# A change to a kernel

A Trainium2 kernel in raw Bass. Each change is traced through the code before it is run; then its result is given, and at the end why.

## The inputs

The reference program's inputs, by name, type and shape:

~~~text
x: float32 [32, 256, 256]
adj: int32 [32, 256, 256]
L0_gnn_Wq: float32 [256, 256]
L0_gnn_Wk: float32 [256, 256]
L0_gnn_Wv: float32 [256, 256]
L0_gnn_Wo: float32 [256, 256]
L0_ffn_gate_w: float32 [1, 256, 8]
L0_ffn_experts: float32 [8, 256, 256]
L1_gnn_W1: float32 [256, 512]
L1_gnn_att_src1: float32 [4, 128]
L1_gnn_att_dst1: float32 [4, 128]
L1_gnn_b1: float32 [512]
L1_gnn_W2: float32 [512, 256]
L1_gnn_att_src2: float32 [1, 256]
L1_gnn_att_dst2: float32 [1, 256]
L1_gnn_b2: float32 [256]
L1_ffn_expert_weights: float32 [8, 256, 256]
L1_ffn_expert_biases: float32 [8, 256]
L1_ffn_mixer_w: float32 [8, 256]
L1_ffn_mixer_b: float32 [8]
~~~

## The kernel

This version passes the check below. Parts that the changes do not touch are left out, as marked.

~~~python
from contextlib import ExitStack
import concourse.bass as bass
from concourse import mybir
ALU = mybir.AluOpType
ACT = mybir.ActivationFunctionType
AX = mybir.AxisListType
F32 = mybir.dt.float32
I32 = mybir.dt.int32
F16 = mybir.dt.float16
U32 = mybir.dt.uint32
P = 128
MASKED = -1e30
LN_EPS = 1e-5
# ... lines 14 to 19 left out
class Event:
    def __init__(self, sem, n, past=None):
        self.sem, self.n, self.past = sem, n, n if past is None else past
    def now(self, i, k=None):
        return i * self.n + (self.past + (self.n if k is None else k))
    def before(self, i, k=None):
        return i * self.n + (self.past - self.n + (self.n if k is None else k))
    def after_all(self, steps):
        return self.past + self.n * steps
    def go_on(self, steps, n=None):
        return Event(self.sem, n or self.n, self.after_all(steps))
def bass_gnn_ffn_stack(nc, x, adj, adj_t, wq, wk, wv, wo, gate_w, routed_w, w1, att_src1, att_dst1, b1,
                       w2, att_src2, att_dst2, b2, expert_w, expert_b, mixer_w, mixer_b, out):
    B, N, D = x.shape
# ... lines 34 to 38 left out
    NE = gate_w.shape[2]
# ... lines 40 to 42 left out
    STEPS = B // 2
    TT = B * NT
    NTOK = B * N
    TOP = N // NE
    CH = P // NE
    SL = NE * TOP
    ST = SL // P
    QSCALE = float(DK) ** -0.5
    BIG = 2.0 * NTOK
    assert NT == 2 and KD == 2 and HC == 4 and SL == 2 * P and EM == 8 and H1 == 4 and KF == 4
    BM_COLMAX, BM_G0 = 1, 3
    BM_CG = BM_G0 + 4 * SINKHORN_ITERS - 1 + 3
    BM_TOP = BM_CG + 1 + 3 * (TOP // 8) + 1
    BM_SLOT = BM_TOP + 1 + 2 * (TOP // 8) + 5 + 2 * (TOP // 8) + 3
    BM_IDX = BM_SLOT + 1
# ... lines 58 to 66 stand in the diff
    with ExitStack() as ctx:
        stage = ctx
        def sb(name, shape, dt=F32):
            return stage.enter_context(nc.sbuf_tensor(name, shape, dt))
        events = []
        def event(name, n=1):
            events.append(Event(ctx.enter_context(nc.semaphore(name)), n))
            return events[-1]
        def events2(name, n=1):
            return [event(f"{name}_{g}", n) for g in range(2)]
# ... lines 77 to 82 left out
        minus_half = sb("minus_half", [P, NT])
# ... lines 84 to 103 left out
        x_in = pair("x_in", [P, NT, D])
        adj_in = pair("adj_in", [P, NT, N], I32)
        x_keep = pair("x_keep", [P, NT, D])
        stats = pair("stats", [P, NT, 6])
        mv = pair("mv", [P, NT, 2])
        var = pair("var", [P, NT])
        rstd = pair("rstd", [P, NT])
# ... lines 111 to 167 left out
        dest_u = sb("dest_u", [P, ST], U32)
        xg = sb("xg", [P, ST, D])
        zr = sb("zr", [P, ST, D])
# ... lines 171 to 207 left out
        def z_turn(g):
            return big[g][:, 0, :].rearrange("p (t n) -> p t n", n=N)
        bank = [big[1][:, b, :] for b in range(2)]
        def bank2(g):
            return bank[g].rearrange("p (t n) -> p t n", n=N)
# ... lines 213 to 223 left out
        x_loaded, adj_loaded = events2("x_loaded", 16), events2("adj_loaded", 16)
        x_kept, adj_used = events2("x_kept"), events2("adj_used")
        z_ready, z_turned, zT_ready = events2("z_ready", 2), events2("z_turned", 2), events2("zT_ready", 2)
        var_ready, rstd_ready = events2("var_ready", 2), events2("rstd_ready", 2)
        qk_made, v_made, q_kept, k_kept_a, k_kept_v, v_hi_kept, v_lo_kept = (events2(s) for s in (
            "qk_made", "v_made", "q_kept", "k_kept_a", "k_kept_v", "v_hi_kept", "v_lo_kept"))
        scores_made, max_ready, exp_done = (events2(s, 4) for s in ("scores_made", "max_ready", "exp_done"))
# ... lines 231 to 237 stand in the diff
        vec_link = event("vec_link", LINKS_A)
        LINKS_START = 4
        z_ready_m, z_turned_m, zT_ready_m, zT_lo_ready_m, var_ready_m, rstd_ready_m = (
            [Event(e.sem, e.n, e.past + 1) for e in both] for both in (
                z_ready, z_turned, zT_ready, zT_lo_ready, var_ready, rstd_ready))
        vec_link_m = Event(vec_link.sem, LINKS_A, vec_link.past + LINKS_START)
        s_step = sem("s_step")
        s_all = sem("s_all")
        s_all2 = sem("s_all2")
        s_dma2 = sem("s_dma2")
        s_mm = sem("s_mm")
        s_dma = sem("s_dma")
# ... lines 250 to 270 stand in the diff
        masked_ready, relu_done = events2("masked_ready", 3), events2("relu_done", 3)
        gat_made, hpre_ready, hexp_done, h_ready = (events2(s, 2) for s in (
            "gat_made", "hpre_ready", "hexp_done", "h_ready"))
        h_turned, hT_ready = events2("h_turned", 2), events2("hT_ready", 2)
        xl2_made, xl2_kept, wide2_made, wide2_kept = (events2(s) for s in (
            "xl2_made", "xl2_kept", "wide2_made", "wide2_kept"))
        gat2_made, x2_ready = events2("gat2_made"), events2("x2_ready")
        z3_ready, z3_turned, z3_hi_ready, z3_lo_ready = (events2(s) for s in (
            "z3_ready", "z3_turned", "z3_hi_ready", "z3_lo_ready"))
        logits_made, shifted, mexp_done, coef_ready = (events2(s) for s in (
            "logits_made", "shifted", "mexp_done", "coef_ready"))
# ... lines 282 to 288 stand in the diff
        def apart(eng):
            eng.sem_inc(waits_over, 1)
        @block.sync
        def _(sp):
            def load(g, event_x, event_adj, src_x, src_adj):
                sp.dma_start(x_in[g][:, :, :], src_x).then_inc(event_x[g].sem, 16)
                sp.dma_start(adj_in[g][:, :, :], src_adj).then_inc(event_adj[g].sem, 16)
            def load_next(i, kept, normed, at, used, event_x, event_adj, src_x, src_adj):
                for g in range(2):
                    sp.wait_ge(kept[g].sem, kept[g].now(i))
                    apart(sp)
                    sp.wait_ge(normed[g].sem, normed[g].now(at, 1))
                    sp.wait_ge(used[g].sem, used[g].now(i))
# ... lines 302 to 311 stand in the diff
                sp.dma_start(dst[:, :, :], src.rearrange("(c p) n -> p c n", p=P)).then_inc(weights_in, 16)
            sp.dma_start(gw_sb[:, :, :], gate_w[0].rearrange("(c p) n -> p c n", p=P)).then_inc(weights_in, 16)
            load_next(0, x_kept, z_ready, 0, adj_used, x_loaded, adj_loaded,
                      lambda b: tiles(x[b]), lambda b: tiles(adj[b]))
            with sp.Fori(0, STEPS - 2) as i:
                store_x1(i)
                load_next(i + 1, x_kept, z_ready_m, i, adj_used, x_loaded, adj_loaded,
                          lambda b: tiles(x[b]), lambda b: tiles(adj[b]))
            store_x1(STEPS - 2)
            store_x1(STEPS - 1)
            for g in range(2):
                sp.wait_ge(x1_stored[g].sem, x1_stored[g].after_all(STEPS))
                sp.wait_ge(gates_kept[g].sem, gates_kept[g].after_all(STEPS))
            sp.dma_start(ew_sb[:, :, :], expert_w.rearrange("(c p) k n -> p c (k n)", p=P)).then_inc(ew_loaded, 16)
            for c in range(KD):
                sp.dma_start(rw_sb[:, c, :, :], routed_w[:, c * P:c * P + P, :].rearrange("e p n -> p e n"))\
                    .then_inc(rw_loaded, 16)
            for dst, src in ((w1_sb[:, :, :], w1.rearrange("(c p) n -> p c n", p=P)),
# ... lines 330 to 339 left out
                sp.dma_start(dst, src).then_inc(weights2_in, 16)
            sp.wait_ge(zeros_ready, 4)
            sp.dma_start(eb_sb[0:EM, :], expert_b).then_inc(weights2_in, 16)
            sp.wait_ge(s_step, BM_TOP)
            sp.dma_start(cand_v_dram, top[:, :]).then_inc(s_dma2, 16)
            sp.dma_start(cand_i_dram, top_f[:, :]).then_inc(s_dma2, 16)
            sp.wait_ge(s_dma2, 2 * 16)
            sp.dma_start(cand[:, :], cand_v_dram.rearrange("(e c) k -> e (c k)", e=NE)).then_inc(s_dma2, 16)
            sp.dma_start(cand_i[:, :], cand_i_dram.rearrange("(e c) k -> e (c k)", e=NE)).then_inc(s_dma2, 16)
            sp.wait_ge(s_step, BM_SLOT)
            sp.dma_start(slots_dram.rearrange("w e k -> e w k"), slot[:, :, :]).then_inc(s_dma2, 16)
            sp.wait_ge(s_dma2, 5 * 16)
            flat = slots_dram.rearrange("w e k -> w (e k)")
            for w in range(2):
                sp.dma_start(tokg[:, w, :], flat[w].rearrange("(a p) -> p a", p=P),
                             allow_slow_non_contiguous=True).then_inc(s_dma2, 16)
            sp.dma_start(tok_row[:, :], flat[0].partition_broadcast(P)).then_inc(s_dma2, 16)
            def store_out(s):
                for g in range(2):
                    sp.wait_ge(experts_used.sem, experts_used.now(s, 8 * g + 8))
                    apart(sp)
# ... lines 361 to 374 stand in the diff
            for g in range(2):
                sp.wait_ge(out_stored[g].sem, out_stored[g].after_all(STEPS))
        @block.gpsimd
        def _(pool):
            for e in events:
                pool.sem_inc(e.sem, e.n)
            nc.gpsimd.memset(ident[:, :], 0.0).then_inc(s_pool, 1)
            nc.gpsimd.memset(ones[:, :], 1.0).then_inc(s_pool, 1)
            pool.wait_ge(s_pool, 2)
            nc.gpsimd.affine_select(out=ident[:, :], in_=ident[:, :], compare_op=ALU.not_equal, fill=1.0, base=0,
                                    pattern=[[-1, P]], channel_multiplier=1).then_inc(s_pool, 1)
            pool.wait_ge(s_pool, 3)
            nc.gpsimd.iota(chunk_base_i[:, :], pattern=[[TT // CH * P, CH], [0, TOP]], base=0,
                           channel_multiplier=0).then_inc(s_pool, 1)
            nc.gpsimd.iota(spare_i[:, :], pattern=[[P, ST]], base=NTOK, channel_multiplier=1).then_inc(s_pool, 1)
            pool.wait_ge(s_pool, 5)
            nc.gpsimd.tensor_copy(chunk_base[:, :], chunk_base_i[:, :]).then_inc(s_pool, 1)
            nc.gpsimd.tensor_copy(spare[:, :], spare_i[:, :]).then_inc(s_pool, 1)
            nc.gpsimd.memset(minus_half[:, :], -0.5).then_inc(consts_ready, 1)
            pool.wait_ge(consts_ready, 1)
            def inverse_root(i, g, k, ready, done):
                pool.wait_ge(ready[g].sem, ready[g].now(i, k))
                nc.gpsimd.tensor_tensor(rstd[g][:, :], var[g][:, :], minus_half[:, :], ALU.pow)\
                    .then_inc(done[g].sem, 1)
            def masks(i):
                for g in range(2):
                    pool.wait_ge(adj_loaded[g].sem, adj_loaded[g].now(i))
                    pool.wait_ge(o_made[g].sem, o_made[g].before(i))
                    apart(pool)
                    nc.gpsimd.tensor_scalar(mask_nm[g][:, :, :], adj_in[g][:, :, :], 0.0, MASKED,
                                            ALU.is_equal, ALU.mult).then_inc(adj_used[g].sem, 1)
            def keep_x(i):
                for g in range(2):
                    pool.wait_ge(x_loaded[g].sem, x_loaded[g].now(i))
                    pool.wait_ge(x1_ready[g].sem, x1_ready[g].before(i))
                    apart(pool)
                    nc.gpsimd.tensor_copy(x_keep[g][:, :, :], x_in[g][:, :, :]).then_inc(x_kept[g].sem, 1)
# ... lines 412 to 424 left out
            pool.wait_ge(s_step, BM_COLMAX)
            nc.gpsimd.partition_all_reduce(colmax[:, :], col[:, :], P, bass.bass_isa.ReduceOp.max)\
                .then_inc(s_pool, 1)
            pool.wait_ge(ew_scaled, 2)
            nc.gpsimd.tensor_tensor(ew_lo[:, :, :], ew_sb[:, :, :], ew_hi[:, :, :], ALU.subtract)\
                .then_inc(weights2_ready, 1)
            pool.wait_ge(s_step, BM_IDX)
            for g in range(2):
                pool.wait_ge(x1_stored[g].sem, x1_stored[g].after_all(STEPS))
            for a in range(ST):
                nc.gpsimd.indirect_dma_start(out=xg[:, a, :], out_offset=None, in_=x1_dram[0:NTOK, :],
                                             in_offset=bass.IndirectOffsetOnAxis(ap=tok_u[:, a:a + 1], axis=0))\
                    .then_inc(s_dma, 16)
            pool.wait_ge(s_step, BM_EQ)
            for a in range(ST):
                nc.gpsimd.affine_select(out=earlier[:, a, :], in_=same[:, a, :], compare_op=ALU.is_gt, fill=0.0,
                                        base=a * P, pattern=[[-1, SL]], channel_multiplier=1)\
                    .then_inc(s_pool, 1)
            pool.wait_ge(s_step, BM_VAR)
            nc.gpsimd.tensor_tensor(rstd[0][:, :], var[0][:, :], minus_half[:, :], ALU.pow).then_inc(s_pool, 1)
            pool.wait_ge(s_step, BM_NEW)
            for a in range(ST):
# ... lines 447 to 452 stand in the diff
                    pool.wait_ge(masked_ready[g].sem, masked_ready[g].before(s))
                    apart(pool)
                    nc.gpsimd.tensor_scalar(mask_ds[g][:, :, :], adj_in[g][:, :, :], 0.0, MASKED,
                                            ALU.is_le, ALU.mult).then_inc(adj_used2[g].sem, 1)
                    pool.wait_ge(adj_used2[g].sem, adj_used2[g].now(s))
                    apart(pool)
                    nc.gpsimd.affine_select(out=mask_ds[g][:, :, :], in_=mask_ds[g][:, :, :],
                                            compare_op=ALU.not_equal, fill=0.0, base=0,
                                            pattern=[[P, NT], [-1, N]], channel_multiplier=1)\
                        .then_inc(mask_ready2[g].sem, 1)
            def keep_x2(s):
                for g in range(2):
                    pool.wait_ge(x_loaded2[g].sem, x_loaded2[g].now(s))
                    pool.wait_ge(x2_ready[g].sem, x2_ready[g].before(s))
                    apart(pool)
                    nc.gpsimd.tensor_copy(x_keep[g][:, :, :], x_in[g][:, :, :]).then_inc(x_kept2[g].sem, 1)
            def second(s, nxt):
                for k in range(NT):
                    for g in range(2):
                        if k == 0:
# ... lines 473 to 475 left out
                            pool.wait_ge(negmax_ready[g].sem, negmax_ready[g].before(s))
                        else:
                            pool.wait_ge(negmax_ready[g].sem, negmax_ready[g].now(s, k))
                        nc.gpsimd.tensor_tensor(wide_masked[g][:, :, :], wide[g][:, :, :],
                                                mask_ds[g][:, k, :].unsqueeze(1).broadcast_to([P, H1, N]), ALU.add)\
# ... lines 481 to 489 stand in the diff
                    nc.gpsimd.tensor_tensor(wide_masked[g][:, 0:NT, :],
                                            wide[g][:, 0, :].unsqueeze(1).broadcast_to([P, NT, N]),
                                            mask_ds[g][:, :, :], ALU.add).then_inc(masked_ready[g].sem, 1)
# ... lines 493 to 501 stand in the diff
            second(STEPS - 1, None)
        @block.scalar
        def _(act):
# ... lines 505 to 528 left out
            def first(i, nxt):
# ... lines 530 to 549 left out
                k2 = 1 if nxt is None else 2
# ... lines 551 to 582 left out
            def turned_z2(s, g):
                act.wait_ge(z_turned2[g].sem, z_turned2[g].now(s))
                nc.scalar.activation(zT_hi[g][:, :, :], turn2(g), ACT.Copy, scale=SPLIT)\
                    .then_inc(zT_ready2[g].sem, 1)
            def second(s, e, nxt):
# ... lines 588 to 648 left out
                def keep_xl2(g):
# ... lines 650 to 654 left out
                    nc.scalar.copy(wide[g][:, 0, :], work[g][:, 0:N]).then_inc(wide2_kept[g].sem, 1)
# ... lines 656 to 678 left out
        def _(pe):
# ... lines 680 to 690 left out
            pe.wait_ge(s_pool, 3)
            def turn_z(g, made, dst, ready, i, k):
                pe.wait_ge(ready[g].sem, ready[g].now(i, k))
# ... lines 694 to 701 left out
            def queries_keys(g, ready, i):
                pe.wait_ge(ready[g].sem, ready[g].now(i, 1))
# ... lines 704 to 713 left out
            def first(i, nxt):
# ... lines 715 to 740 left out
                def values(k):
                    g, u = k % 2, k // 2
                    t, c = u // KD, u % KD
                    if u == 0:
                        pe.wait_ge(gates_kept[g].sem, gates_kept[g].before(i))
# ... lines 746 to 786 left out
                k2 = 1 if nxt is None else 2
# ... lines 788 to 793 left out
                for g in range(2):
                    pe.wait_ge(zT_lo_ready_m[g].sem, zT_lo_ready_m[g].now(i, k2))
# ... lines 796 to 810 left out
            for n in range(SINKHORN_ITERS):
                pe.wait_ge(s_step, BM_G0 + 4 * n + 1)
                nc.tensor.matmul(big[0][:, 0, 0:NE], ones[:, :], col[:, :], start=True, stop=True).then_inc(s_mm, 1)
            pe.wait_ge(s_step, BM_CG)
# ... lines 815 to 817 left out
            pe.wait_ge(s_step, BM_Z)
            transposes(work2(0), zr).then_inc(s_mm, 1)
# ... lines 820 to 826 left out
            pe.wait_ge(s_step, BM_Y)
            for a in range(ST):
                ins = product(work[0][:, a * D:a * D + D], lambda c: same[:, c, a * P:a * P + P],
                              lambda c: yr[:, c, :], ST)
# ... lines 831 to 833 left out
            pe.wait_ge(s_step, BM_NEW)
            def experts(e, m):
# ... lines 836 to 841 left out
                for w, zt in ((ew_hi, z3_hi), (ew_hi, z3_lo), (ew_lo, z3_hi)):
                    for c in range(KD):
                        ins = nc.tensor.matmul(bank[m % 2][:, :], zt[g][:, c, t * P:t * P + P],
                                               w[:, c, two * 2 * D:two * 2 * D + 2 * D], start=(n == 0), stop=(n == 5))
# ... lines 846 to 852 stand in the diff
                def ex(n=1):
                    for _ in range(n):
                        if e is not None:
# ... lines 856 to 861 left out
                def w1_product(g, t):
                    if g == 0:
                        pe.wait_ge(zT_lo_ready2[0].sem, zT_lo_ready2[0].now(s))
                        pe.wait_ge(xl2_kept[1].sem, xl2_kept[1].before(s))
# ... lines 866 to 872 left out
                def cols_product(g):
                    if g == 1:
                        pe.wait_ge(zT_lo_ready2[1].sem, zT_lo_ready2[1].now(s))
                    pe.wait_ge(x2_ready[g].sem, x2_ready[g].before(s))
# ... lines 877 to 881 left out
                def wide_rows(g):
                    pe.wait_ge(cols_kept[g].sem, cols_kept[g].now(s))
                    if g == 0:
                        pe.wait_ge(turn_kept2_a.sem, turn_kept2_a.before(s))
                        pe.wait_ge(turn_kept2_v.sem, turn_kept2_v.before(s))
# ... lines 887 to 897 left out
                for g in range(2):
                    if e is not None:
                        pe.wait_ge(z3_ready[g].sem, z3_ready[g].now(e))
                        pe.wait_ge(experts_used.sem, experts_used.before(e))
# ... lines 902 to 947 left out
                def rows2(g):
                    pe.wait_ge(xl2_kept[g].sem, xl2_kept[g].now(s))
                    source_rows(work[g][:, 0:N], lambda t: xl2[g][:, t, D:D + 1]).then_inc(wide2_made[g].sem, 1)
# ... lines 951 to 997 left out
                for g in range(2):
                    pe.wait_ge(exp_done2[g].sem, exp_done2[g].now(s, 3))
                    if nxt is not None:
                        pe.wait_ge(zT_lo_ready2[g].sem, zT_lo_ready2[g].now(nxt))
# ... lines 1002 to 1023 left out
        def _(v):
# ... lines 1025 to 1032 left out
            class Links:
                def __init__(self, ev, i):
                    self.ev, self.i, self.k = ev, i, 0
                def __call__(self, ins):
                    self.k += 1
                    ins.then_inc(self.ev.sem, 1)
                    v.wait_ge(self.ev.sem, self.ev.now(self.i, self.k))
            def moments(link, g, src, ready):
                for t in range(NT):
                    ins = nc.vector.bn_stats(stats[g][:, t, :], src[:, t, :])
                link(ins)
                apart(v)
                for t in range(NT):
                    ins = nc.vector.bn_aggr(mv[g][:, t, :], stats[g][:, t, :])
                link(ins)
                nc.vector.tensor_scalar(var[g][:, :], mv[g][:, :, 1], LN_EPS, None, ALU.add).then_inc(ready, 1)
            def normalise(g, dst, src, done):
                for t in range(NT):
                    ins = nc.vector.tensor_scalar(dst[:, t, :], src[:, t, :], mv[g][:, t, 0:1],
                                                  rstd[g][:, t:t + 1], ALU.subtract, ALU.mult)
                ins.then_inc(done, 1)
            def start_moments(link, s, g, ready):
                v.wait_ge(x_loaded[g].sem, x_loaded[g].now(s))
# ... lines 1056 to 1061 stand in the diff
                nc.vector.scalar_tensor_tensor(out=lo[g][:, :, :], in0=src, scalar=SPLIT,
                                               in1=hi[g][:, :, :], op0=ALU.mult, op1=ALU.subtract)\
                    .then_inc(zT_lo_ready[g].sem, 1)
# ... lines 1065 to 1070 left out
            def keep_v_lo(s, g):
                v.wait_ge(v_hi_kept[g].sem, v_hi_kept[g].now(s))
                nc.vector.scalar_tensor_tensor(out=v_lo[g][:, :, :], in0=turn2(g), scalar=1 / SPLIT,
                                               in1=v_hi[g][:, :, :], op0=ALU.mult, op1=ALU.subtract)\
                    .then_inc(v_lo_kept[g].sem, 1)
            def first(i, nxt, link):
                for k in range(8 + 2):
                    if k < 8:
                        g, u = k % 2, k // 2
                        v.wait_ge(scores_made[g].sem, scores_made[g].now(i, u + 1))
                        if u == 0:
                            v.wait_ge(adj_used[g].sem, adj_used[g].now(i))
# ... lines 1083 to 1090 left out
                    if k >= 2:
                        for h in range(2):
# ... lines 1093 to 1095 left out
                            both = probsT_hi[k % 2], probsT_lo[k % 2]
# ... lines 1097 to 1107 left out
                for g in range(2):
                    v.wait_ge(exp_done[g].sem, exp_done[g].now(i, 4))
                    link(nc.vector.reciprocal(rinv[g][:, :], rowsum[g][:, :]))
                    v.wait_ge(o_made[g].sem, o_made[g].now(i))
                    nc.vector.scalar_tensor_tensor(
# ... lines 1113 to 1115 left out
                        op0=ALU.max, op1=ALU.mult).then_inc(o_ready[g].sem, 1)
                if nxt is not None:
                    keep_k(nxt, 0)
                k2 = 1 if nxt is None else 2
                for g in range(2):
                    v.wait_ge(x_kept[g].sem, x_kept[g].now(i))
                    v.wait_ge(y_made[g].sem, y_made[g].now(i))
                    v.wait_ge(x1_stored[g].sem, x1_stored[g].before(i))
                    nc.vector.scalar_tensor_tensor(out=x1[g][:, :, :], in0=work2(g), scalar=1 / (SPLIT * PROB_SPLIT),
                                                   in1=x_keep[g][:, :, :], op0=ALU.mult, op1=ALU.add)\
                        .then_inc(x1_ready[g].sem, 1)
                    v.wait_ge(x1_ready[g].sem, x1_ready[g].now(i))
# ... lines 1128 to 1133 stand in the diff
                for g in range(2):
                    turned_z_lo(g, work2(g), z2T_hi, z2T_lo, zT_ready_m, i, k2)
                if nxt is not None:
                    keep_k(nxt, 1)
                    keep_v_lo(nxt, 1)
                for g in range(2):
                    v.wait_ge(gates_made[g].sem, gates_made[g].now(i))
                    nc.vector.tensor_scalar(gates[:, bass.ds(i * (2 * NT) + g * NT, NT), :],
                                            work[g][:, 0:NT * NE].rearrange("p (t e) -> p t e", e=NE),
                                            GATE_FLOOR * SPLIT ** 2, SPLIT ** -2, ALU.max, ALU.mult)\
                        .then_inc(gates_kept[g].sem, 1)
                assert link.k == LINKS_A - (LINKS_START if nxt is None else 0), link.k
            link = Links(vec_link, 0)
            for g in range(2):
# ... lines 1148 to 1154 stand in the diff
            for n, (full, hi, lo) in enumerate(((wq_sb, wq_hi, wq_lo), (wk_sb, wk_hi, wk_lo), (wv_sb, wv_hi, wv_lo),
                                                  (gw_sb, gw_hi, gw_lo))):
                nc.vector.tensor_scalar(hi[:, :, :], full[:, :, :], SPLIT, None, ALU.mult).then_inc(setup_step, 1)
                v.wait_ge(setup_step, 2 + 2 * n + 1)
                nc.vector.scalar_tensor_tensor(out=lo[:, :, :], in0=full[:, :, :], scalar=SPLIT, in1=hi[:, :, :],
                                               op0=ALU.mult, op1=ALU.subtract).then_inc(setup_step, 1)
# ... lines 1161 to 1163 left out
            with v.Fori(0, STEPS - 1) as i:
                first(i, i + 1, Links(vec_link_m, i))
            first(STEPS - 1, None, Links(vec_link_m, STEPS - 1))
            step = [0]
            def chain(ins):
                step[0] += 1
                ins.then_inc(s_step, 1)
                v.wait_ge(s_step, step[0])
# ... lines 1172 to 1195 left out
            for g in range(2):
                v.wait_ge(gates_kept[g].sem, gates_kept[g].after_all(STEPS))
                v.wait_ge(x1_stored[g].sem, x1_stored[g].after_all(STEPS))
# ... lines 1199 to 1201 left out
            v.wait_ge(s_pool, P_COLMAX)
# ... lines 1203 to 1247 left out
            v.wait_ge(s_pool, P_BASE)
# ... lines 1249 to 1272 left out
            v.wait_ge(s_pool, P_EARLIER)
# ... lines 1274 to 1279 left out
            for a in range(ST):
                chain(nc.vector.bn_stats(stats[0][:, a, :], xg[:, a, :]))
                chain(nc.vector.bn_aggr(mv[0][:, a, :], stats[0][:, a, :]))
            chain(nc.vector.tensor_scalar(var[0][:, :], mv[0][:, :, 1], LN_EPS, None, ALU.add))
            assert step[0] == BM_VAR
            v.wait_ge(s_pool, P_RSTD)
            for a in range(ST):
                chain(nc.vector.tensor_scalar(zr[:, a, :], xg[:, a, :], mv[0][:, a, 0:1], rstd[0][:, a:a + 1],
                                              ALU.subtract, ALU.mult))
            assert step[0] == BM_Z
# ... lines 1290 to 1292 left out
            for a in range(ST):
                chain(nc.vector.tensor_scalar(yr[:, a, :], work[1][:, a * D:a * D + D], tokg[:, 1, a:a + 1], None,
                                              ALU.mult))
            assert step[0] == BM_Y
            v.wait_ge(s_mm, M_SUMMED)
            for a in range(ST):
                chain(nc.vector.scalar_tensor_tensor(out=xg[:, a, :], in0=work[0][:, a * D:a * D + D],
# ... lines 1300 to 1305 stand in the diff
                    v.wait_ge(turn_made2.sem, turn_made2.now(s, 2 * g + 2))
                if k == 2:
                    v.wait_ge(turn_made2.sem, turn_made2.now(s, 4 + 2 * g + 2))
                apart(v)
                for h in range(H1 if k < NT else NT):
                    ins = nc.vector.tensor_tensor_reduce(probs[g][:, h, :], wide_masked[g][:, h, :], relu[g][:, h, :],
# ... lines 1312 to 1331 stand in the diff
                    for _ in range(n):
                        if e is None:
                            return
# ... lines 1335 to 1340 left out
                        for b in range(2):
                            ins = nc.vector.scalar_tensor_tensor(
                                out=acc[g][:, t, :], in0=bank[m % 2][:, b * D:b * D + D],
                                scalar=coef_low[g][:, t, 2 * two + b:2 * two + b + 1], in1=acc[g][:, t, :],
                                op0=ALU.mult, op1=ALU.add)
                            if b == 0:
                                expert(ins)
                        ins.then_inc(experts_used.sem, 1)
                def xl_kept(g):
                    v.wait_ge(xl_made[g].sem, xl_made[g].now(s))
                    nc.vector.tensor_scalar(xl[g][:, 0, :], big[0][:, 0, :], SPLIT ** -2, None, ALU.mult)\
# ... lines 1352 to 1355 left out
                for g in range(2):
                    if e is not None:
                        v.wait_ge(z3_turned[g].sem, z3_turned[g].now(e))
                        v.wait_ge(z3_hi_ready[g].sem, z3_hi_ready[g].now(e))
                        nc.vector.scalar_tensor_tensor(out=z3_lo[g][:, :, :], in0=bank2(g), scalar=SPLIT,
# ... lines 1361 to 1367 stand in the diff
                    for g in range(2):
                        v.wait_ge(logits_made[g].sem, logits_made[g].now(e))
                        prep(nc.vector.scalar_tensor_tensor(
                            out=mix[g][:, :, :], in0=bank[g][:, 0:NT * EM].rearrange("p (t e) -> p t e", e=EM),
                            scalar=1.0 / SPLIT ** 2, in1=mb_b[:, :].unsqueeze(1).broadcast_to([P, NT, EM]),
                            op0=ALU.mult, op1=ALU.add))
                        prep(nc.vector.tensor_reduce(mixs[g][:, :], mix[g][:, :, :], AX.X, ALU.max))
                        nc.vector.tensor_tensor(mix[g][:, :, :], mix[g][:, :, :],
                                                mixs[g][:, :].unsqueeze(2).broadcast_to([P, NT, EM]), ALU.subtract)\
                            .then_inc(shifted[g].sem, 1)
                if e is not None:
                    for g in range(2):
                        v.wait_ge(mexp_done[g].sem, mexp_done[g].now(e))
                        prep(nc.vector.tensor_reduce(mixs[g][:, :], mix[g][:, :, :], AX.X, ALU.add))
                        prep(nc.vector.reciprocal(mixs[g][:, :], mixs[g][:, :]))
                        nc.vector.tensor_tensor(coef[g][:, :, 0:EM], mix[g][:, :, :],
                                                mixs[g][:, :].unsqueeze(2).broadcast_to([P, NT, EM]), ALU.mult)\
# ... lines 1385 to 1387 left out
                if e is not None:
                    for g in range(2):
# ... lines 1390 to 1392 left out
                        v.wait_ge(out_stored[g].sem, out_stored[g].before(e))
                        v.wait_ge(mixb_made[g].sem, mixb_made[g].now(e))
                        nc.vector.tensor_tensor(acc[g][:, :, :], x2[g][:, :, :], bank2(g), ALU.add)\
# ... lines 1396 to 1402 left out
                for j in range(6):
# ... lines 1404 to 1410 left out
                        nc.vector.scalar_tensor_tensor(out=hpre[g][:, :], in0=hexp[g][:, :], scalar=1.0,
                                                       in1=hpre[g][:, :], op0=ALU.min, op1=ALU.max)\
                            .then_inc(h_ready[g].sem, 1)
# ... lines 1414 to 1421 stand in the diff
                        v.wait_ge(gat_made[g].sem, gat_made[g].now(s, k + 1))
                        if k == 1:
                            v.wait_ge(h_turned[g].sem, h_turned[g].now(s, 1))
                        for h in range(H1):
                            ins = nc.vector.scalar_tensor_tensor(
                                out=hpre[g][:, h * F1:h * F1 + F1], in0=work[g][:, h * F1:h * F1 + F1],
                                scalar=rinv[g][:, 4 * k + h:4 * k + h + 1], in1=b1_b[:, h * F1:h * F1 + F1],
                                op0=ALU.mult, op1=ALU.add)
# ... lines 1430 to 1439 stand in the diff
                        turned_z2_lo(nxt, g)
                row_max(s, 0, 2)
                ex(2)
# ... lines 1443 to 1447 left out
                att(ins)
                for g in range(2):
                    v.wait_ge(gat2_made[g].sem, gat2_made[g].now(s))
                    v.wait_ge(x_kept2[g].sem, x_kept2[g].now(s))
                    for t in range(NT):
                        ins = nc.vector.scalar_tensor_tensor(out=x2[g][:, t, :], in0=work2(g)[:, t, :],
                                                             scalar=rinv[g][:, 8 + t:9 + t], in1=b2_b[:, :],
                                                             op0=ALU.mult, op1=ALU.add)
                    att(ins)
                    nc.vector.tensor_tensor(x2[g][:, :, :], x2[g][:, :, :], x_keep[g][:, :, :], ALU.add)\
# ... lines 1458 to 1481 stand in the diff
            second(None, STEPS - 1, None)
_INS = ['x', 'adj', 'adj_t', 'L0_gnn_Wq', 'L0_gnn_Wk', 'L0_gnn_Wv', 'L0_gnn_Wo', 'L0_ffn_gate_w', 'L0_ffn_experts',
        'L1_gnn_W1', 'L1_gnn_att_src1', 'L1_gnn_att_dst1', 'L1_gnn_b1', 'L1_gnn_W2', 'L1_gnn_att_src2',
        'L1_gnn_att_dst2', 'L1_gnn_b2', 'L1_ffn_expert_weights', 'L1_ffn_expert_biases', 'L1_ffn_mixer_w',
        'L1_ffn_mixer_b']
def kernel(**inputs):
# ... lines 1488 to 1492 left out
    laid['adj_t'] = _np.transpose(inputs['adj'], (0, 2, 1))
# ... lines 1494 to 1497 left out
    for name in _INS:
        a = _np.ascontiguousarray(laid[name])
        arrays[f"in_{name}_dram"] = a
        args.append(nc.dram_tensor(f"in_{name}_dram", a.shape, _mybir.dt.from_np(a.dtype), kind="ExternalInput").ap())
    args.append(nc.dram_tensor("out_0_dram", inputs['x'].shape, _mybir.dt.float32, kind="ExternalOutput").ap())
# ... lines 1503 to 1505 left out
~~~

## The check

Each version is built for the chip and then run in the instruction-level simulator with its race detector on. The run must end, and the outputs must be finite and agree with the reference within bounds. A version can fail by a data race, a semaphore race, a deadlock, NaN or inf, wrong values, a read of memory that it has not written, or a refusal by the build. The simulator fills memory that was never written with NaN and refuses most reads of bytes that still belong to an earlier tile.

## Change 1, to the kernel above

~~~diff
--- before.py
+++ after.py
@@ -58,9 +58,12 @@
     BM_EQ = BM_IDX + ST
     BM_VAR = BM_EQ + 8 + 2 * ST + 1
     BM_Z, BM_Y, BM_NEW = BM_VAR + ST, BM_VAR + 2 * ST, BM_VAR + 3 * ST
+    BM_VAR2 = BM_NEW + 3
+    BM_Z2 = BM_VAR2 + 1
     M_CG, M_ZT, M_ROUTED, M_SUMMED = (SINKHORN_ITERS + n for n in range(1, 5))
-    P_BASE, P_COLMAX, P_EARLIER, P_RSTD = 7, 8, 8 + ST, 9 + ST
+    P_BASE, P_COLMAX, P_EARLIER, P_RSTD, P_RSTD2 = 7, 8, 8 + ST, 9 + ST, 10 + ST
     x1_dram = nc.dram_tensor("x1_dram", (NTOK + SL, D), F32, kind="Internal").ap()
+    z1_dram = nc.dram_tensor("z1_dram", (NTOK + SL, D), F32, kind="Internal").ap()
     cand_v_dram = nc.dram_tensor("cand_v_dram", (P, TOP), F32, kind="Internal").ap()
     cand_i_dram = nc.dram_tensor("cand_i_dram", (P, TOP), F32, kind="Internal").ap()
     slots_dram = nc.dram_tensor("slots_dram", (2, NE, TOP), F32, kind="Internal").ap()
@@ -231,7 +234,7 @@
         turn_made, turn_kept_v, turn_kept_a = (event(s, 16) for s in ("turn_made", "turn_kept_v", "turn_kept_a"))
         o_made, o_ready, o_turned, oT_ready = (events2(s) for s in ("o_made", "o_ready", "o_turned", "oT_ready"))
         y_made, x1_ready = events2("y_made"), events2("x1_ready")
-        x1_stored = events2("x1_stored", 16)
+        x1_stored, z_stored = events2("x1_stored", 16), events2("z_stored", 16)
         gates_made, gates_kept = events2("gates_made"), events2("gates_kept")
         LINKS_A = 10
         zT_lo_ready = events2("zT_lo_ready", 2)
@@ -250,21 +253,18 @@
         s_pool = sem("s_pool")
         rw_loaded = sem("rw_loaded")
         routed_stored = sem("routed_stored")
-        (x_loaded2, adj_loaded2, x_kept2, adj_used2, var_ready2, rstd_ready2) = (
-            [e.go_on(STEPS) for e in both] for both in (
-                x_loaded, adj_loaded, x_kept, adj_used, var_ready, rstd_ready))
-        z_ready2, z_turned2, zT_ready2, zT_lo_ready2 = (
-            [e.go_on(STEPS, 1) for e in both] for both in (z_ready, z_turned, zT_ready, zT_lo_ready))
+        x_loaded2, adj_loaded2, x_kept2, adj_used2 = (
+            [e.go_on(STEPS) for e in both] for both in (x_loaded, adj_loaded, x_kept, adj_used))
+        z_turned2, zT_ready2, zT_lo_ready2, var_ready2, rstd_ready2 = (
+            [e.go_on(STEPS, 1) for e in both] for both in (z_turned, zT_ready, zT_lo_ready, var_ready, rstd_ready))
+        z_loaded2 = [e.go_on(STEPS) for e in x1_stored]
         negmax_ready, exp_done2 = ([e.go_on(STEPS, 3) for e in both] for both in (max_ready, exp_done))
         turn_made2, turn_kept2_v, turn_kept2_a = (turn_made.go_on(STEPS, 10), turn_kept_v.go_on(STEPS, 4),
                                                   turn_kept_a.go_on(STEPS, 6))
         mask_ready2 = events2("mask_ready2")
-        LINKS_ATT = 4 + 4 + 2 * 2 + 3
-        var_ready2_m, rstd_ready2_m = ([Event(e.sem, e.n, e.past + 1) for e in both] for both in (
-            var_ready2, rstd_ready2))
+        LINKS_ATT = 4 + 2 * 2 + 3
         cols_made = events2("cols_made")
         link_att, link_prep, link_exp = vec_link.go_on(STEPS, LINKS_ATT), event("link_prep", 10), event("link_exp", 16)
-        link_att_m = Event(link_att.sem, LINKS_ATT, link_att.past + LINKS_START)
         xl_made, xl_kept_0, xl_kept_1 = events2("xl_made"), events2("xl_kept_0"), events2("xl_kept_1")
         cols_kept, wide_made, wide_kept_v, wide_kept_a = (events2(s) for s in (
             "cols_kept", "wide_made", "wide_kept_v", "wide_kept_a"))
@@ -282,7 +282,7 @@
         coef_turned, coefT_ready, mixb_made, acc_ready = (events2(s) for s in (
             "coef_turned", "coefT_ready", "mixb_made", "acc_ready"))
         experts_made, experts_used = event("experts_made", 16), event("experts_used", 16)
-        out_stored = events2("out_stored", 16)
+        out_stored = [e.go_on(STEPS) for e in z_stored]
         block = ctx.enter_context(nc.Block())
         def tiles(ap):
             return ap.rearrange("(t p) d -> p t d", p=P)
@@ -302,10 +302,15 @@
                     apart(sp)
                     load(g, event_x, event_adj, src_x((i + 1) * 2 + g), src_adj((i + 1) * 2 + g))
             def store_x1(i):
+                k2 = 1 if i is STEPS - 1 else 2
                 for g in range(2):
                     sp.wait_ge(x1_ready[g].sem, x1_ready[g].now(i))
                     sp.dma_start(tiles(x1_dram[bass.ds((i * 2 + g) * N, N), :]), x1[g][:, :, :])\
                         .then_inc(x1_stored[g].sem, 16)
+                for g in range(2):
+                    sp.wait_ge(z_ready_m[g].sem, z_ready_m[g].now(i, k2))
+                    sp.dma_start(tiles(z1_dram[bass.ds((i * 2 + g) * N, N), :]), z[g][:, :, :])\
+                        .then_inc(z_stored[g].sem, 16)
             for g in range(2):
                 load(g, x_loaded, adj_loaded, tiles(x[g]), tiles(adj[g]))
             for dst, src in ((wq_sb, wq), (wk_sb, wk), (wv_sb, wv), (wo_sb, wo)):
@@ -361,14 +366,24 @@
                     sp.dma_start(tiles(out[s * 2 + g]), acc[g][:, :, :]).then_inc(out_stored[g].sem, 16)
             def x1_of(b):
                 return tiles(x1_dram[bass.ds(b * N, N), :])
-            sp.wait_ge(routed_stored, 32)
-            for g in range(2):
-                load(g, x_loaded2, adj_loaded2, x1_of(g), tiles(adj_t[g]))
-            load_next(0, x_kept2, z_ready2, 0, adj_used2, x_loaded2, adj_loaded2,
-                      x1_of, lambda b: tiles(adj_t[b]))
+            def load2(g, b):
+                sp.dma_start(z[g][:, :, :], tiles(z1_dram[bass.ds(b * N, N), :])).then_inc(z_loaded2[g].sem, 16)
+                sp.dma_start(x_in[g][:, :, :], x1_of(b)).then_inc(x_loaded2[g].sem, 16)
+                sp.dma_start(adj_in[g][:, :, :], tiles(adj_t[b])).then_inc(adj_loaded2[g].sem, 16)
+            def load_next2(i):
+                for g in range(2):
+                    sp.wait_ge(z_turned2[g].sem, z_turned2[g].now(i))
+                    apart(sp)
+                    sp.wait_ge(x_kept2[g].sem, x_kept2[g].now(i))
+                    sp.wait_ge(adj_used2[g].sem, adj_used2[g].now(i))
+                    apart(sp)
+                    load2(g, (i + 1) * 2 + g)
+            sp.wait_ge(routed_stored, 64)
+            for g in range(2):
+                load2(g, g)
+            load_next2(0)
             with sp.Fori(0, STEPS - 2) as i:
-                load_next(i + 1, x_kept2, z_ready2, i + 1, adj_used2, x_loaded2, adj_loaded2,
-                          x1_of, lambda b: tiles(adj_t[b]))
+                load_next2(i + 1)
                 store_out(i)
             store_out(STEPS - 2)
             store_out(STEPS - 1)
@@ -447,6 +462,15 @@
                 nc.gpsimd.indirect_dma_start(out=x1_dram, in_=xg[:, a, :], in_offset=None,
                                              out_offset=bass.IndirectOffsetOnAxis(ap=dest_u[:, a:a + 1], axis=0))\
                     .then_inc(routed_stored, 16)
+            pool.wait_ge(s_step, BM_VAR2)
+            nc.gpsimd.tensor_tensor(rstd[0][:, :], var[0][:, :], minus_half[:, :], ALU.pow).then_inc(s_pool, 1)
+            pool.wait_ge(s_step, BM_Z2)
+            for g in range(2):
+                pool.wait_ge(z_stored[g].sem, z_stored[g].after_all(STEPS))
+            for a in range(ST):
+                nc.gpsimd.indirect_dma_start(out=z1_dram, in_=zr[:, a, :], in_offset=None,
+                                             out_offset=bass.IndirectOffsetOnAxis(ap=dest_u[:, a:a + 1], axis=0))\
+                    .then_inc(routed_stored, 16)
             def masks2(s):
                 for g in range(2):
                     pool.wait_ge(adj_loaded2[g].sem, adj_loaded2[g].now(s))
@@ -481,9 +505,6 @@
                             .then_inc(masked_ready[g].sem, 1)
                     if k == 0:
                         keep_x2(s)
-                if nxt is not None:
-                    for g in range(2):
-                        inverse_root(s, g, 1, var_ready2_m, rstd_ready2_m)
                 for g in range(2):
                     pool.wait_ge(wide2_kept[g].sem, wide2_kept[g].now(s))
                     pool.wait_ge(negmax_ready[g].sem, negmax_ready[g].now(s, 2))
@@ -493,9 +514,7 @@
                 if nxt is not None:
                     masks2(nxt)
                 for g in range(2):
-                    inverse_root(s, g, 1 if nxt is None else 2, var_ready2_m, rstd_ready2_m)
-            for g in range(2):
-                inverse_root(0, g, 1, var_ready2, rstd_ready2)
+                    inverse_root(s, g, 1, var_ready2, rstd_ready2)
             masks2(0)
             with pool.Fori(0, STEPS - 1) as i:
                 second(i, i + 1)
@@ -846,7 +865,7 @@
                         n += 1
                 ins.then_inc(experts_made.sem, 1)
             def turn_z2(s, g):
-                pe.wait_ge(z_ready2[g].sem, z_ready2[g].now(s))
+                pe.wait_ge(z_loaded2[g].sem, z_loaded2[g].now(s))
                 transposes(turn2(g), z[g]).then_inc(z_turned2[g].sem, 1)
             def second(s, e, nxt):
                 unit = [0]
@@ -1056,6 +1075,7 @@
                 moments(link, g, x_in[g], ready[g].sem)
             def start_normalise(g, ready, done, i):
                 v.wait_ge(ready[g].sem, ready[g].now(i, 1))
+                v.wait_ge(z_stored[g].sem, z_stored[g].before(i))
                 normalise(g, z[g], x_in[g], done[g].sem)
             def turned_z_lo(g, src, hi, lo, ready, i, k):
                 v.wait_ge(ready[g].sem, ready[g].now(i, k))
@@ -1128,6 +1148,8 @@
                     moments(link, g, x1[g], var_ready[g].sem)
                 for g in range(2):
                     v.wait_ge(rstd_ready_m[g].sem, rstd_ready_m[g].now(i, k2))
+                    if nxt is None:
+                        v.wait_ge(z_stored[g].sem, z_stored[g].before(i))
                     normalise(g, z[g], x1[g], z_ready[g].sem)
                 if nxt is not None:
                     keep_v_lo(nxt, 0)
@@ -1148,7 +1170,8 @@
                 start_moments(link, 0, g, var_ready)
             assert link.k == LINKS_START
             for g in range(2):
-                start_normalise(g, rstd_ready, z_ready, 0)
+                v.wait_ge(rstd_ready[g].sem, rstd_ready[g].now(0, 1))
+                normalise(g, z[g], x_in[g], z_ready[g].sem)
             for g in range(2):
                 turned_z_lo(g, z_turn(g), zT_hi, zT_lo, zT_ready, 0, 1)
             v.wait_ge(weights_in, 5 * 16)
@@ -1300,6 +1323,20 @@
                                                      scalar=times[:, a:a + 1], in1=xg[:, a, :],
                                                      op0=ALU.mult, op1=ALU.add))
             assert step[0] == BM_NEW
+            for a in range(ST):
+                ins = nc.vector.bn_stats(stats[0][:, a, :], xg[:, a, :])
+            chain(ins)
+            for a in range(ST):
+                ins = nc.vector.bn_aggr(mv[0][:, a, :], stats[0][:, a, :])
+            chain(ins)
+            chain(nc.vector.tensor_scalar(var[0][:, :], mv[0][:, :, 1], LN_EPS, None, ALU.add))
+            assert step[0] == BM_VAR2
+            v.wait_ge(s_pool, P_RSTD2)
+            for a in range(ST):
+                ins = nc.vector.tensor_scalar(zr[:, a, :], xg[:, a, :], mv[0][:, a, 0:1], rstd[0][:, a:a + 1],
+                                              ALU.subtract, ALU.mult)
+            chain(ins)
+            assert step[0] == BM_Z2
             def row_max(s, g, k):
                 v.wait_ge(relu_done[g].sem, relu_done[g].now(s, k + 1))
                 if k == 1:
@@ -1312,20 +1349,14 @@
                                                          -SLOPE, -2 * MASKED, ALU.add, ALU.min,
                                                          negmax[g][:, k, h:h + 1])
                 ins.then_inc(negmax_ready[g].sem, 1)
-            def start_moments2(link, s, g, ready):
-                v.wait_ge(x_loaded2[g].sem, x_loaded2[g].now(s))
-                moments(link, g, x_in[g], ready[g].sem)
-            def last_normalise(g, s, k):
-                v.wait_ge(rstd_ready2_m[g].sem, rstd_ready2_m[g].now(s, k))
+            def last_normalise(g, s):
+                v.wait_ge(rstd_ready2[g].sem, rstd_ready2[g].now(s))
                 normalise(g, z3[g], x2[g], z3_ready[g].sem)
             def turned_z2_lo(s, g):
                 v.wait_ge(zT_ready2[g].sem, zT_ready2[g].now(s))
                 nc.vector.scalar_tensor_tensor(out=zT_lo[g][:, :, :], in0=turn2(g), scalar=SPLIT,
                                                in1=zT_hi[g][:, :, :], op0=ALU.mult, op1=ALU.subtract)\
                     .then_inc(zT_lo_ready2[g].sem, 1)
-            def start_normalise2(g, ready, i):
-                v.wait_ge(ready[g].sem, ready[g].now(i, 1))
-                normalise(g, z[g], x_in[g], z_ready2[g].sem)
             def second(s, e, nxt):
                 unit = [0]
                 def ex(n=1):
@@ -1361,7 +1392,7 @@
                                                        in1=z3_hi[g][:, :, :], op0=ALU.mult, op1=ALU.subtract)\
                             .then_inc(z3_lo_ready[g].sem, 1)
                         if g == 0:
-                            last_normalise(1, e, 1 if s is None else 2)
+                            last_normalise(1, e)
                     if s is not None:
                         keep_wide(g)
                 if e is not None:
@@ -1414,8 +1445,6 @@
                     if j + 1 < 4:
                         row_max(s, (j + 1) % 2, (j + 1) // 2)
                     ex(1)
-                    if nxt is not None and j in (3, 4):
-                        start_moments2(att, nxt, j - 3, var_ready2_m)
                     if 1 <= j < 5:
                         g, k = (j - 1) % 2, (j - 1) // 2
                         att(nc.vector.reciprocal(rinv[g][:, 4 * k:4 * k + 4], rowsum[g][:, 4 * k:4 * k + 4]))
@@ -1430,10 +1459,6 @@
                         ins.then_inc(hpre_ready[g].sem, 1)
                     if j == 1:
                         ex(1)
-                    if nxt is not None:
-                        if j == 5:
-                            for g in range(2):
-                                start_normalise2(g, rstd_ready2_m, s)
                 ex(1)
                 if nxt is not None:
                     for g in range(2):
@@ -1458,24 +1483,18 @@
                         .then_inc(x2_ready[g].sem, 1)
                     v.wait_ge(x2_ready[g].sem, x2_ready[g].now(s))
                     if g == 1:
-                        last_normalise(0, s, 1 if nxt is None else 2)
+                        last_normalise(0, s)
                         ex(1)
                     moments(att, g, x2[g], var_ready2[g].sem)
-                assert att.k == LINKS_ATT - (LINKS_START if nxt is None else 0), att.k
-            att = Links(link_att, 0)
-            for g in range(2):
-                start_moments2(att, 0, g, var_ready2)
-            assert att.k == LINKS_START
-            for g in range(2):
-                start_normalise2(g, rstd_ready2, 0)
+                assert att.k == LINKS_ATT, att.k
             for g in range(2):
                 turned_z2_lo(0, g)
-            att, prep, expert = Links(link_att_m, 0), None, None
+            att, prep, expert = Links(link_att, 0), None, None
             second(0, None, 1)
             with v.Fori(0, STEPS - 2) as i:
-                att, prep, expert = Links(link_att_m, i + 1), Links(link_prep, i), Links(link_exp, i)
+                att, prep, expert = Links(link_att, i + 1), Links(link_prep, i), Links(link_exp, i)
                 second(i + 1, i, i + 2)
-            att, prep, expert = (Links(link_att_m, STEPS - 1), Links(link_prep, STEPS - 2),
+            att, prep, expert = (Links(link_att, STEPS - 1), Links(link_prep, STEPS - 2),
                                  Links(link_exp, STEPS - 2))
             second(STEPS - 1, STEPS - 2, None)
             prep, expert = Links(link_prep, STEPS - 1), Links(link_exp, STEPS - 1)
~~~

### Trace

1. Hunks in order.
 - Constants: BM_VAR2, BM_Z2, P_RSTD2 and a new DRAM tensor `z1_dram`.
 - Events: `z_stored` is new. `z_loaded2` continues `x1_stored`, and `out_stored` continues `z_stored`. `var_ready2` and `rstd_ready2` drop to 1 per step, LINKS_ATT goes from 15 to 11, and the `_m` variants go.
 - SP: `store_x1` also stores z. `load2`/`load_next2` load z, x1 and adj_t. The `routed_stored` wait becomes 64.
 - Pool: one more pow and a second scatter from `zr`. One inverse root per step is removed.
 - PE: `turn_z2` waits on `z_loaded2`.
 - Vector: `z_stored` waits in stage 1, an extra LayerNorm of `xg` into `zr`, and stage-2 normalise of x_in removed.

2. Values of `z_ready` in stage 1. The initial `sem_inc` gives past=2, and the prologue normalise makes 3. In step i with a successor, `start_normalise` gives 2i+4 and the x1 normalise gives 2i+5. `z_ready_m` has past 3, so now(i,2)=2i+5, the x1 version. For the last step k2=1 gives 2(STEPS-1)+4, its only normalise. Does `i is STEPS - 1` choose rightly? A loop variable is another object, so k2=2. The final call passes an equal small Python int, so k2=1, and the STEPS-2 call gets 2.

3. Can z be overwritten while its store reads it? The next writer after the step-i store is `start_normalise` in step i+1, which waits `z_stored[g].before(i+1)` = 16(i+1)+16, so stores 0..i have landed. Its call is left out, but its other wait must be step i's first rstd value, 2i+4, which is `rstd_ready_m` with i; the same i then serves `before`. The x1 normalise of that step follows on the same engine. The last step has no `start_normalise` and carries its own wait under `if nxt is None`. The prologue needs none. At step 0 the target is 16, already present.

4. Could SP and Vector block each other? SP runs load_next(0), store_x1(0), load_next(1), store_x1(1), and so on. Step i of Vector needs the loads of step i+1, which load_next(i) issues before store_x1(i). The z store of step i needs only work of step i. Vector in step i+1 needs store i, issued before load_next(i+1). No cycle appears in the printed order.

5. Shared semaphores. Two stores of one g are never in flight together: z store i+1 needs `z_ready` of step i+1, which waited for store i. Out stores begin only after `routed_stored` 64, and Pool reached its second scatter after `z_stored.after_all(STEPS)`. For `z_loaded2` on `x1_stored`, SP, Pool and Vector all wait `x1_stored.after_all(STEPS)` before the routed phase ends, so no z load increment can meet them. The Trainium skill's page on DMA warns that two DMAs in flight on one semaphore can fill each other's count. Here load i+1 waits `z_turned2.now(i)`, which PE gives only after `z_loaded2.now(i)`.

6. Extra LayerNorm. After BM_NEW there are three `chain` calls (stats, aggr, add) = BM_VAR2, then one after the two normalises = BM_Z2; the asserts agree. The two bn_stats write separate slices and the chain waits on the second one's completion. The Trainium skill's DVE page says that the per-op DRAIN does not make a same-engine read-after-write safe and names a semaphore as one cure, and each dependent pair here has one. P_RSTD was 9+ST; the scatters increment `routed_stored`, so the added pow is 10+ST = P_RSTD2. Is `rstd[0]` overwritten while in use? Its earlier reads finish by BM_Z. `zr` was read by PE's transposes, whose products led to BM_Y and BM_NEW, so they are done.

7. The scatter into `z1_dram` uses `dest_u`, with spare rows starting at NTOK and a table of NTOK+SL rows, so it stays within bounds. It follows both `z_stored` waits, so scattered rows land after the plain stores. Four scatters of 16 make 64, hence SP's loads see both tables complete. Rows below NTOK are all written by the stores of 2*STEPS batches. Values: unrouted tokens get LN(x1), routed tokens LN of the updated row, as the removed code computed.

8. First stage-2 load of z. PE's last reads of z precede `gates_kept.after_all`, which SP waited on; the z store is done by step 7. x_in and adj_in readers of stage 1 are likewise finished. A stage-2 buffer that reused `zr` or `xg` would have its first computed writes after these loads, thus after 64.

9. Stage-2 counts. Stage 1 gives var_ready 1+STEPS+(STEPS-1)=2·STEPS, so go_on(STEPS,1) starts correctly; each step adds one by `moments(att, g, x2[g], ...)`. Pool waits now(s,1), and `last_normalise` waits now(s). Links: four reciprocals, four from x2 moments, three other `att(ins)` = 11. The same three make the old 15 with the four removed. Stage-1 vec_link totals 4+10(STEPS-1)+6 = 10·STEPS, so the base fits.

10. Reuse without the removed waits. `rstd[g]` is rewritten by Pool after var_ready2(s+1), which Vector gives after `last_normalise` of step s in its queue. `var[g]` is rewritten after Vector waited rstd_ready2(s). `mv[1]` is read by `last_normalise(1, e)` in the next call, before its own moments. x_in is read only by `keep_x2`, which waits `x_loaded2`; reload waits `x_kept2`.

11. Does PE lose protection on `turn2(g)` now that z no longer comes from Vector? Its earlier z contents are read by ACT and then by `turned_z2_lo`; PE waits `zT_lo_ready2.now(s)` before the W1 products. The later probability transposes wait `zT_lo_ready2.now(nxt)`. The first-layer transposes that use the banks are kept under turn_kept2 before PE multiplies by them. The exact call position is left out, and no printed line shows a reader escaping. At s=0, z_loaded2 follows all of the Vector's routed phase.

12. Deadlock in stage 2? load_next2(i+1) needs z_turned2(i+1), x_kept2(i+1) and adj_used2(i+1). Pool gives x_kept2(i+1) after x2_ready of step i. None of these needs store_out(i), whose first dependant is `out_stored.before(i+1)` in the following call. PE's turn of s+1 needs load_next2(s), whose inputs are z_turned2(s), adj_used2(s) and x_kept2(s), all available early in step s. It closes.

13. Forecast: a pass. The riskiest new access is the DMA store of z beside Vector's rewriting, closed by `v.wait_ge(z_stored[g].sem, z_stored[g].before(i))`. The remaining doubt is the PSUM bank under `turn_z2`, whose calls are unseen.

Verdict before the run: it passes the check (chance of passing: 80 in 100).

### Result

The version passed the check. It also gave the right result on a Trainium2 chip.

## Why change 1 passed

A near version failed with a data race:

~~~text
RaceCondition: Single-core race (core 0)
WRITE(z_0) without proper synchronization with prior op READ(z_0) that updates z_stored_0 to 256, but this WRITE only waited on z_stored_0 >= 240. The prior op is SDMA packets on HWDGE queue of SP (qSPDynamicHW) engines 0,1,2,3,4,5,6,7,8,9,10,11,12,13,14,15 (#127 on engine 0).
Prior Instruction I-145 :  SP DMACopy wait:S[z_ready_0]>=33 out=[dt.float32@z1_dram_set+1835008:[[256, 128], [32768, 2], [1, 256]]] in=[dt.float32@z_0_set:[[512, 128], [256, 2], [1, 256]]] queue=qSPDynamicHW mode=Copy oob_is_err=True cce_op=AluOpType.bypass single_packet=False ant_dge_precooked=True  update:S[z_stored_0]+=16
[cut]
~~~

From that version to this one:

~~~diff
--- before.py
+++ after.py
@@ -1149,4 +1149,6 @@
                 for g in range(2):
                     v.wait_ge(rstd_ready_m[g].sem, rstd_ready_m[g].now(i, k2))
+                    if nxt is None:
+                        v.wait_ge(z_stored[g].sem, z_stored[g].before(i))
                     normalise(g, z[g], x1[g], z_ready[g].sem)
                 if nxt is not None:
~~~

The tightest place is `z[g]` in the last step of the first phase. SP's DMA in `store_x1` reads `z[g]` while Vector goes on to its next `normalise`. In steps with a successor, `start_normalise` waits on `z_stored[g].before(i)` before writing. The last step makes no such write, so its only write, `normalise(g, z[g], x1[g], z_ready[g].sem)`, needs the same wait under `if nxt is None`.

The near version lacks exactly those two lines, and its message fits them. The store waits for `z_ready_0` >= 33; 2i+5 = 33 gives i = 14. The output offset 1835008 is 28 batches of 65536 elements, again i = 14. That store brings `z_stored_0` to 16 + 15·16 = 256. Vector had last waited for 240 = 14·16 + 16, the `before(14)` of `start_normalise` in step 14. The writer is cut from the message; it is likely the step-15 `normalise`. With the lines present, `before(15)` = 256 covers the store.

The deciding rule comes from the message: a compute write over a buffer that an earlier SP DMA reads needs a wait that covers that read, here one for the semaphore value that the read posts. The Trainium skill's DMA page agrees that only the full completion count shows a DMA finished.

The trace in hindsight. The forecast was right. Step 3 decided it: it separated the last step, which has no `start_normalise`, and named its own wait under `if nxt is None`. Step 3's `start_normalise` call sits in left-out lines; the near run's 240 supports the index `i` read there. Step 11 rested on an unseen position of the `turn_z2` calls; the run found no conflict there in the simulator, and the chip gave the right result. The same runs met none of the deadlocks that steps 4 and 12 ruled out.

To carry over. When a DMA store is added from a buffer that a pipelined loop rewrites, check each writer of that buffer in the peeled last step too, because the wait may sit on a writer that the last step skips.
